# A change to a kernel

A Trainium2 kernel in raw Bass. Each change is traced through the code before it is run; then its result is given, and at the end why.

## The inputs

The reference program's inputs, by name, type and shape:

~~~text
x: float32 [32, 64, 128]
ctx_1024: float32 [32, 64, 128]
L0_xattn_Wq: float32 [128, 128]
L0_xattn_bq: float32 [128]
L0_xattn_Wk: float32 [128, 128]
L0_xattn_bk: float32 [128]
L0_xattn_Wv: float32 [128, 128]
L0_xattn_bv: float32 [128]
L0_xattn_Wo: float32 [128, 128]
L0_xattn_bo: float32 [128]
L0_ffn_router_w: float32 [8, 128]
L0_ffn_router_b: float32 [8]
L0_ffn_w1: float32 [8, 512, 128]
L0_ffn_b1: float32 [8, 512]
L0_ffn_w2: float32 [8, 128, 512]
L0_ffn_b2: float32 [8, 128]
L0_ffn_ln_w: float32 [128]
L0_ffn_ln_b: float32 [128]
~~~

## The kernel

This version passes the check below.

~~~python
from contextlib import ExitStack
import concourse.bass as bass
from concourse import mybir
ALU = mybir.AluOpType
ACT = mybir.ActivationFunctionType
AX = mybir.AxisListType
F32 = mybir.dt.float32
F16 = mybir.dt.float16
BF16 = mybir.dt.bfloat16
P = 128
D = 128
HEADS = 16
HD = D // HEADS
BATCH, SEQ = 32, 64
TOKENS = BATCH * SEQ
PAIRS = TOKENS // P
SLOTS = 3
STAGES = 4
EXPERTS = 8
FF = 512
FC = FF // P
BLOCKS = TOKENS // 512
BT = 512 // P
EPS_OUT = 1e-12
WARM = 10
CHUNK = 4
SCALE = float(HD) ** -0.5
EPS_IN = 1e-5
def attention(nc, x1, w_hi, w_lo, x, ctxT, w4, consts, bo, w_ffn):
    with ExitStack() as stack:
        def sb(name, shape, dt=F32):
            return stack.enter_context(nc.sbuf_tensor(name, shape, dt))
        def pb(name, shape, dt=F32):
            return stack.enter_context(nc.psum_tensor(name, shape, dt))
        def sem(name):
            return stack.enter_context(nc.semaphore(name))
        x_sb = sb("x_sb", [P, PAIRS, D])
        x_res = sb("x_res", [P, PAIRS, D])
        w_raw = sb("w_raw", [P, 2 * EXPERTS, 512])
        ctx_sb = [sb(f"ctx{i}", [P, P]) for i in range(SLOTS)]
        w = sb("w", [P, 4, D])
        cst = sb("cst", [P, P + 11])
        id32, mh, mm, b_col = cst[:, 0:P], cst[:, P:P + 4], cst[:, P + 4:P + 8], cst[:, P + 8:P + 11]
        bq_s = sb("bq_s", [P, 1])
        bo_row = sb("bo_row", [P, D])
        bv_mat = sb("bv_mat", [P, P])
        bvo = sb("bvo", [P, D])
        id16 = sb("id16", [P, P], F16)
        sel = sb("sel", [P, 4, 4, 96], F16)
        stats = sb("stats", [P, PAIRS, 6])
        mv = sb("mv", [P, PAIRS, 2])
        half = sb("half", [P, PAIRS])
        veps = sb("veps", [P, PAIRS])
        rstd = sb("rstd", [P, PAIRS])
        nmr = sb("nmr", [P, PAIRS])
        nmean = sb("nmean", [P, PAIRS])
        xh = [sb(f"xh{i}", [P, D]) for i in range(SLOTS)]
        xr = [sb(f"xr{i}", [P, D]) for i in range(SLOTS)]
        cols = [sb(f"cols{i}", [P, 2, P]) for i in range(SLOTS)]
        qk = [sb(f"qk{i}", [P, 2, P]) for i in range(SLOTS)]
        qk_hi = [sb(f"qk_hi{i}", [P, 2, P], F16) for i in range(SLOTS)]
        qk_lo = [sb(f"qk_lo{i}", [P, 2, P], F16) for i in range(SLOTS)]
        kbd = [sb(f"kbd{i}", [P, 4, P], F16) for i in range(SLOTS)]
        q_stack = [sb(f"q_stack{i}", [P, 4, P], F16) for i in range(SLOTS)]
        k_stack = [sb(f"k_stack{i}", [P, 4, P], F16) for i in range(SLOTS)]
        qbd = [sb(f"qbd{i}", [P, 4, 4, P], F16) for i in range(SLOTS)]
        vbd = [sb(f"vbd{i}", [P, 2, 8, 17]) for i in range(SLOTS)]
        nmax = [sb(f"nmax{i}", [P, 4, 32], F16) for i in range(SLOTS)]
        pT = [sb(f"pT{i}", [P, 4, 256]) for i in range(SLOTS)]
        rden = [sb(f"rden{i}", [P, 8, 2]) for i in range(SLOTS)]
        att = [sb(f"att{i}", [P, 8, 2, HD]) for i in range(SLOTS)]
        psS = pb("psS", [P, 2, 512])
        psT = pb("psT", [P, 2, 512])
        psR = [pb("psRq", [P, 4, P]), pb("psRk", [P, 4, P])]
        psA = pb("psA", [P, 512])
        psV = pb("psV", [P, 512])
        act_warm = sb("act_warm", [P, 1])
        warm = sb("warm", [P, 512], BF16)
        warm_ready = sem("warm_ready")
        x_in = [sem(f"x_in{c}") for c in range(PAIRS // CHUNK)]
        wraw_in = [sem(f"wraw_in{i}") for i in range(4)]
        hi_split = sem("hi_split")
        lo_split = sem("lo_split")
        ctx_in = sem("ctx_in")
        w_in = sem("w_in")
        c_in = sem("c_in")
        const_ready = sem("const_ready")
        pool_const = sem("pool_const")
        stats_raw = sem("stats_raw")
        stats_ready = sem("stats_ready")
        rs = sem("rs")
        bvo_ps = sem("bvo_ps")
        bvo_sb = sem("bvo_sb")
        res_ready = sem("res_ready")
        xh_ready = sem("xh_ready")
        xr_ready = sem("xr_ready")
        colsT = sem("colsT")
        cols_sb = sem("cols_sb")
        qkv_ps = sem("qkv_ps")
        qkv_sb = sem("qkv_sb")
        bd_ready = sem("bd_ready")
        s_ps = sem("s_ps")
        max_ready = sem("max_ready")
        mT_ps = sem("mT_ps")
        rep_ps = sem("rep_ps")
        rep_sb = sem("rep_sb")
        mT_sb = sem("mT_sb")
        qbd_ready = sem("qbd_ready")
        hi_ready = sem("hi_ready")
        t_ps = sem("t_ps")
        exp_ready = sem("exp_ready")
        pv_ps = sem("pv_ps")
        rden_ready = sem("rden_ready")
        att_ready = sem("att_ready")
        out_done = sem("out_done")
        x_t = x.rearrange("(t p) d -> p t d", p=P)
        block = stack.enter_context(nc.Block())
        def steps(engine, step):
            for v in range(STAGES):
                step(v, v)
            with engine.Fori(0, (PAIRS - STAGES) // SLOTS) as i:
                for k in range(SLOTS):
                    step(i * SLOTS + (STAGES + k), STAGES + k, True)
            for v in range(PAIRS, PAIRS + STAGES):
                step(v, v)
        def runs(v0, lag, steady):
            return steady or 0 <= v0 - lag < PAIRS
        @block.sync
        def _(sp):
            sp.dma_start(x_sb[:, 0:CHUNK, :], x_t[:, 0:CHUNK, :]).then_inc(x_in[0], 16)
            sp.dma_start(w[:], w4).then_inc(w_in, 16)
            sp.dma_start(ctx_sb[0][:], ctxT[:, 0:P]).then_inc(ctx_in, 16)
            for c in range(1, PAIRS // CHUNK):
                sp.dma_start(x_sb[:, c * CHUNK:(c + 1) * CHUNK, :],
                             x_t[:, c * CHUNK:(c + 1) * CHUNK, :]).then_inc(x_in[c], 16)
            for v in range(1, PAIRS):
                sp.wait_ge(ctx_in, 16 * v)
                if v >= SLOTS:
                    sp.wait_ge(qkv_ps, v - SLOTS + 1)
                sp.dma_start(ctx_sb[v % SLOTS][:], ctxT[:, v * P:(v + 1) * P]).then_inc(ctx_in, 16)
                if v == 2:
                    for i in range(4):
                        sp.dma_start(w_raw[:, 4 * i:4 * i + 4, :], w_ffn[:, 4 * i:4 * i + 4, :]).then_inc(wraw_in[i], 16)
        @block.gpsimd
        def _(pool):
            g = nc.gpsimd
            g.memset(half[:], -0.5).then_inc(pool_const, 1)
            for i in range(SLOTS):
                g.memset(vbd[i][:], 0.0).then_inc(pool_const, 1)
                g.memset(nmax[i][:], 0.0).then_inc(pool_const, 1)
            pool.wait_ge(pool_const, 1 + 2 * SLOTS)
            for i in range(SLOTS):
                g.memset(k_stack[i][96:P], 1.0).then_inc(pool_const, 1)
            pool.wait_ge(pool_const, 1 + 3 * SLOTS)
            for i in range(SLOTS):
                for b in range(2):
                    g.memset(vbd[i][64 * b:64 * b + 64, b, :, 16:17], 1.0).then_inc(pool_const, 1)
            pool.wait_ge(pool_const, 1 + 5 * SLOTS)
            def rstd_of(c):
                t = slice(c * CHUNK, (c + 1) * CHUNK)
                pool.wait_ge(stats_ready, (c + 1) * CHUNK)
                g.tensor_scalar(veps[:, t], mv[:, t, 1], EPS_IN, 1.0, ALU.add, ALU.mult).then_inc(rs, 1)
                g.tensor_scalar(nmean[:, t], mv[:, t, 0], -1.0, 1.0, ALU.mult, ALU.mult).then_inc(rs, 1)
                pool.wait_ge(rs, 4 * c + 2)
                g.tensor_tensor(rstd[:, t], veps[:, t], half[:, t], ALU.pow).then_inc(rs, 1)
                pool.wait_ge(rs, 4 * c + 3)
                g.tensor_tensor(nmr[:, t], nmean[:, t], rstd[:, t], ALU.mult).then_inc(rs, 1)
                pool.wait_ge(rs, 4 * c + 4)
            def normalise(v, s, reused):
                at = bass.ds(v, 1)
                g.tensor_tensor(xr[s][:], x_sb[:, at, :].rearrange("p a d -> p (a d)"),
                                rstd[:, at].to_broadcast([P, D]), ALU.mult).then_inc(xr_ready, 1)
                if reused:
                    pool.wait_ge(colsT, v - (SLOTS - 1))
                    pool.nop()
                pool.wait_ge(xr_ready, v + 1)
                pool.nop()
                g.tensor_tensor(xh[s][:], xr[s][:], nmr[:, at].to_broadcast([P, D]), ALU.add).then_inc(xh_ready, 1)
            def residual(v):
                at = bass.ds(v, 1)
                g.tensor_tensor(x_res[:, at, :].rearrange("p a d -> p (a d)"),
                                x_sb[:, at, :].rearrange("p a d -> p (a d)"), bvo[:], ALU.add).then_inc(res_ready, 1)
            def low_part(v):
                at = bass.ds(v, 1)
                pool.wait_ge(hi_split, v + 1)
                pool.nop()
                g.tensor_tensor(w_lo[:, at, :].rearrange("p a d -> p (a d)"),
                                w_raw[:, at, :].rearrange("p a d -> p (a d)"),
                                w_hi[:, at, :].rearrange("p a d -> p (a d)"), ALU.subtract).then_inc(lo_split, 1)
            rstd_of(0)
            for v in range(SLOTS):
                normalise(v, v, False)
            for c in range(1, PAIRS // CHUNK):
                rstd_of(c)
            normalise(SLOTS, 0, True)
            pool.wait_ge(bvo_sb, 1)
            with pool.Fori(0, (PAIRS - STAGES) // SLOTS) as i:
                for k in range(SLOTS):
                    residual(i * SLOTS + k)
                    normalise(i * SLOTS + (STAGES + k), (STAGES + k) % SLOTS, True)
                    low_part(i * SLOTS + k)
            for v in range(PAIRS - STAGES, PAIRS):
                residual(v)
                low_part(v)
        @block.vector
        def _(dve):
            v_ = nc.vector
            v_.memset(warm[:], 0.0).then_inc(warm_ready, 1)
            def chunk_stats(c):
                dve.wait_ge(x_in[c], 16)
                for t in range(c * CHUNK, (c + 1) * CHUNK):
                    v_.bn_stats(stats[:, t, :], x_sb[:, t, :]).then_inc(stats_raw, 1)
                for t in range(c * CHUNK, (c + 1) * CHUNK):
                    dve.wait_ge(stats_raw, t + 1)
                    v_.bn_aggr(mv[:, t, :], stats[:, t, :]).then_inc(stats_ready, 1)
            chunk_stats(0)
            dve.wait_ge(c_in, 32)
            v_.tensor_copy(id16[:], id32).then_inc(const_ready, 1)
            v_.memset(sel[:], 0.0).then_inc(const_ready, 1)
            v_.memset(bv_mat[:], 1.0).then_inc(const_ready, 1)
            v_.tensor_scalar(bq_s[:], b_col[:, 0:1], SCALE, None, ALU.mult).then_inc(const_ready, 1)
            dve.wait_ge(const_ready, 4)
            for i, blocks in enumerate(((0, 2), (1,), (0, 1), (2,))):
                for k in blocks:
                    v_.tensor_copy(sel[:, i, :, 32 * k:32 * k + 32],
                                   id16[:].rearrange("p (g c) -> p g c", g=4)).then_inc(const_ready, 1)
            v_.tensor_scalar(bv_mat[:], bv_mat[:], b_col[:, 2:3], None, ALU.mult).then_inc(const_ready, 1)
            dve.wait_ge(bvo_ps, 1)
            v_.tensor_tensor(bvo[:], psV[:, 0:D], bo_row[:], ALU.add).then_inc(bvo_sb, 1)
            for c in range(1, PAIRS // CHUNK):
                chunk_stats(c)
            def step(v, v0, steady=False):
                s = v0 % SLOTS
                s1, s2, s3 = (v0 - 1) % SLOTS, (v0 - 2) % SLOTS, (v0 - 3) % SLOTS
                def largest(h):
                    dve.wait_ge(s_ps, 2 * v - 1 + h)
                    v_.tensor_reduce(nmax[s1][:, 2 * h:2 * h + 2, 0:4],
                                     psS[:, :, 0:256].rearrange("p g (h k) -> p g h k", h=4),
                                     AX.X, ALU.max, negate=True).then_inc(max_ready, 1)
                if runs(v0, 1, steady):
                    largest(0)
                if runs(v0, 2, steady):
                    dve.wait_ge(mT_sb, v - 1)
                    for j in range(4):
                        last = v_.tensor_scalar(qbd[s2][:, :, j, :], q_stack[s2][:], mm[:, j:j + 1], None, ALU.mult)
                    last.then_inc(qbd_ready, 1)
                if runs(v0, 3, steady) or runs(v0, 4, steady):
                    dve.wait_ge(pv_ps, v - 2)
                if runs(v0, 3, steady):
                    pv = psV[:, P:P + 272].rearrange("p (h b c) -> p h b c", h=8, b=2)
                    v_.reciprocal(rden[s3][:], pv[:, :, :, 16]).then_inc(rden_ready, 1)
                if runs(v0, 4, steady):
                    dve.wait_ge(res_ready, v - 3)
                    t = bass.ds(v - 4, 1)
                    v_.tensor_tensor(x1[:, t, :].rearrange("p a d -> p (a d)"), psV[:, 0:D],
                                     x_res[:, t, :].rearrange("p a d -> p (a d)"), ALU.add).then_inc(out_done, 1)
                if runs(v0, 3, steady):
                    dve.wait_ge(rden_ready, v - 2)
                    for h2 in range(2):
                        r = slice(64 * h2, 64 * h2 + 64)
                        for b in range(2):
                            last = v_.tensor_tensor(att[s3][64 * b:64 * b + 64, :, h2, :],
                                                    pv[r, :, b, 8 * h2:8 * h2 + 8],
                                                    rden[s3][r, :, b:b + 1].to_broadcast([64, 8, 8]), ALU.mult)
                    last.then_inc(att_ready, 1)
                if runs(v0, 0, steady):
                    dve.wait_ge(qkv_sb, v + 1)
                    v_.tensor_copy(qk_hi[s][:], qk[s][:]).then_inc(hi_ready, 1)
                    dve.wait_ge(hi_ready, v + 1)
                    v_.tensor_tensor(qk_lo[s][:], qk[s][:], qk_hi[s][:], ALU.subtract)
                    for j in range(4):
                        last = v_.tensor_scalar(kbd[s][:, j, :], qk_hi[s][:, 1, :], mh[:, j:j + 1], None, ALU.mult)
                    last.then_inc(bd_ready, 1)
                if runs(v0, 1, steady):
                    largest(1)
            dve.wait_ge(pool_const, 1 + 5 * SLOTS)
            steps(dve, step)
        @block.scalar
        def _(act):
            a = nc.scalar
            a.dma_start(cst[:], consts).then_inc(c_in, 16)
            a.dma_start(bo_row[:], bo.to_broadcast([P, D])).then_inc(c_in, 16)
            act.wait_ge(pool_const, 1)
            a.activation(act_warm[:], half[:, 0:1], ACT.Exp)
            act.wait_ge(c_in, 32)
            act.wait_ge(const_ready, 11)
            act.wait_ge(pool_const, 1 + 5 * SLOTS)
            for i in range(4):
                act.wait_ge(wraw_in[i], 16)
            def step(v, v0, steady=False):
                s, s1, s2 = v0 % SLOTS, (v0 - 1) % SLOTS, (v0 - 2) % SLOTS
                first, last = runs(v0, 0, steady), runs(v0, 4, steady)
                if first or last:
                    act.wait_ge(colsT, v + 1)
                    c0, c1 = (0 if first else 1), (2 if last else 1)
                    a.copy(cols[s][:, c0:c1, :], psA[:, c0 * P:c1 * P]).then_inc(cols_sb, 1)
                if runs(v0, 1, steady):
                    act.wait_ge(rep_ps, v)
                    a.copy(q_stack[s1][0:96], psR[0][0:96])
                    a.copy(k_stack[s1][0:96], psR[1][0:96]).then_inc(rep_sb, 1)
                if runs(v0, 2, steady):
                    act.wait_ge(mT_ps, v - 1)
                    a.copy(q_stack[s2][96:P], psR[0][96:P].rearrange("p g q -> p (g q)")[:, 0:256].bitcast(F16)
                           .rearrange("p (g q) -> p g q", g=4)).then_inc(mT_sb, 1)
                if first:
                    act.wait_ge(qkv_ps, v + 1)
                    a.activation(qk[s][:, 1, :], psA[:, P:2 * P], ACT.Identity, bias=b_col[:, 1:2])
                    a.activation(qk[s][:, 0, :], psA[:, 0:P], ACT.Identity, bias=bq_s[:, 0:1], scale=SCALE)
                    for b in range(2):
                        r = slice(64 * b, 64 * b + 64)
                        ins = a.copy(vbd[s][r, b, :, 0:16],
                                     psA[r, 2 * P:3 * P].rearrange("p (h c) -> p h c", h=8))
                    ins.then_inc(qkv_sb, 1)
                if runs(v0, 2, steady):
                    act.wait_ge(t_ps, v - 1)
                    a.activation(pT[s2][:].rearrange("p g q -> p (g q)"), psT[:].rearrange("p a q -> p (a q)"),
                                 ACT.Exp).then_inc(exp_ready, 1)
                if runs(v0, 3, steady):
                    at = bass.ds(v - 3, 1)
                    a.copy(w_hi[:, at, :].rearrange("p a d -> p (a d)"),
                           w_raw[:, at, :].rearrange("p a d -> p (a d)")).then_inc(hi_split, 1)
            steps(act, step)
        @block.tensor
        def _(pe):
            t_ = nc.tensor
            pe.wait_ge(warm_ready, 1)
            for _ in range(WARM):
                t_.matmul(psS[:, 0, :], warm[:, 0:P], warm[:], start=True, stop=True)
            pe.wait_ge(w_in, 16)
            pe.wait_ge(const_ready, 11)
            t_.matmul(psV[:, 0:D], bv_mat[:], w[:, 3, :], start=True, stop=True).then_inc(bvo_ps, 1)
            def scores(v, v0, h):
                s1 = (v0 - 1) % SLOTS
                if h == 0:
                    pe.wait_ge(bd_ready, v)
                if v0 > 1 or h:
                    pe.wait_ge(max_ready, 2 * v - 2 + h)
                for gl in range(2):
                    g0 = 32 * (2 * h + gl)
                    for b in range(2):
                        c = slice(64 * b, 64 * b + 64)
                        last = t_.matmul(psS[c, gl, 0:256], qk_hi[s1][g0:g0 + 32, 0, c],
                                         kbd[s1][g0:g0 + 32, :, c], start=True, stop=True)
                last.then_inc(s_ps, 1)
            def step(v, v0, steady=False):
                s, s1, s2, s3, s4 = (v0 % SLOTS, (v0 - 1) % SLOTS, (v0 - 2) % SLOTS, (v0 - 3) % SLOTS,
                                     (v0 - 4) % SLOTS)
                if runs(v0, 0, steady) or runs(v0, 4, steady):
                    if v0 > 0 and runs(v0, 1, steady):
                        pe.wait_ge(qkv_sb, v)
                    if not runs(v0, 1, steady) and v0 > PAIRS:
                        pe.wait_ge(cols_sb, v)
                    if runs(v0, 0, steady):
                        pe.wait_ge(xh_ready, v + 1)
                        last = t_.transpose(psA[:, 0:P], xh[s][:], id32)
                    if runs(v0, 4, steady):
                        pe.wait_ge(att_ready, v - 3)
                        last = t_.transpose(psA[:, P:2 * P], att[s4][:].rearrange("p h b c -> p (h b c)"), id32)
                    last.then_inc(colsT, 1)
                if runs(v0, 1, steady):
                    scores(v, v0, 0)
                    if v0 > 1:
                        pe.wait_ge(rep_sb, v - 1)
                    for i in range(2):
                        for g in range(4):
                            t_.matmul(psR[i][0:96, g, :], sel[:, 2 * i, g, :], qk_hi[s1][:, i, :],
                                      start=True, stop=False)
                            last = t_.matmul(psR[i][0:96, g, :], sel[:, 2 * i + 1, g, :], qk_lo[s1][:, i, :],
                                             start=False, stop=True)
                    last.then_inc(rep_ps, 1)
                if runs(v0, 2, steady):
                    pe.wait_ge(max_ready, 2 * v - 2)
                    if v0 > 2:
                        pe.wait_ge(mT_sb, v - 2)
                    mT = psR[0][96:P].rearrange("p g q -> p (g q)")[:, 0:256].bitcast(F16)
                    for g in range(4):
                        last = t_.transpose(mT[:, P * g:P * g + P], nmax[s2][:, g, :], id16[:])
                    last.then_inc(mT_ps, 1)
                if runs(v0, 3, steady):
                    pe.wait_ge(exp_ready, v - 2)
                    if v0 > 3:
                        pe.wait_ge(att_ready, v - 3)
                    for hp in range(8):
                        last = t_.matmul(psV[:, P + 34 * hp:P + 34 * hp + 34],
                                         pT[s3][:, hp // 2, P * (hp % 2):P * (hp % 2) + P],
                                         vbd[s3][:, :, hp, :], start=True, stop=True)
                if runs(v0, 4, steady):
                    pe.wait_ge(cols_sb, v + 1)
                    last = t_.matmul(psV[:, 0:P], cols[s][:, 1, :], w[:, 3, :], start=True, stop=True)
                if runs(v0, 3, steady) or runs(v0, 4, steady):
                    last.then_inc(pv_ps, 1)
                if runs(v0, 0, steady):
                    pe.wait_ge(cols_sb, v + 1)
                    pe.wait_ge(ctx_in, 16 * v + 16)
                    t_.matmul(psA[:, 0:P], w[:, 0, :], cols[s][:, 0, :], start=True, stop=True)
                    t_.matmul(psA[:, P:2 * P], w[:, 1, :], ctx_sb[s][:], start=True, stop=True)
                    t_.matmul(psA[:, 2 * P:3 * P], ctx_sb[s][:], w[:, 2, :], start=True, stop=True).then_inc(qkv_ps, 1)
                if runs(v0, 1, steady):
                    scores(v, v0, 1)
                if runs(v0, 2, steady):
                    pe.wait_ge(qbd_ready, v - 1)
                    if v0 > 2:
                        pe.wait_ge(exp_ready, v - 2)
                    for g in range(4):
                        for b in range(2):
                            c = slice(64 * b, 64 * b + 64)
                            last = t_.matmul(psT[c, g // 2, 256 * (g % 2):256 * (g % 2) + 256],
                                             k_stack[s2][:, g, c], qbd[s2][:, g, :, c], start=True, stop=True)
                    last.then_inc(t_ps, 1)
            steps(pe, step)
def experts(nc, x1, w_hi, w_lo, rows, cols, b1, b2, out):
    with ExitStack() as stack:
        def sb(name, shape, dt=F32):
            return stack.enter_context(nc.sbuf_tensor(name, shape, dt))
        def pb(name, shape, dt=F32):
            return stack.enter_context(nc.psum_tensor(name, shape, dt))
        def sem(name):
            return stack.enter_context(nc.semaphore(name))
        row_sb = sb("row_sb", [P, 2 * D + 2 * EXPERTS])
        ln_w, ln_b = row_sb[:, 0:D], row_sb[:, D:2 * D]
        r_b, iota = row_sb[:, 2 * D:2 * D + EXPERTS], row_sb[:, 2 * D + EXPERTS:]
        col_sb = sb("col_sb", [P, P + EXPERTS])
        id32, r_w = col_sb[:, 0:P], col_sb[:, P:]
        b1_sb = sb("b1_sb", [P, EXPERTS, FC])
        b1_now = sb("b1_now", [P, FC])
        b2_sb = sb("b2_sb", [EXPERTS, D])
        half = sb("f_half", [P, PAIRS])
        mraw = sb("mraw", [P, PAIRS, 6])
        mv = sb("f_mv", [P, PAIRS, 2])
        veps = sb("f_veps", [P, PAIRS])
        rstd = sb("f_rstd", [P, PAIRS])
        oraw = sb("oraw", [P, PAIRS, 6])
        omv = sb("omv", [P, PAIRS, 2])
        oveps = sb("oveps", [P, PAIRS])
        orstd = sb("orstd", [P, PAIRS])
        acc = sb("acc", [P, PAIRS, D])
        xT = sb("xT", [P, TOKENS])
        xT_hi = sb("xT_hi", [P, TOKENS], F16)
        xT_lo = sb("xT_lo", [P, TOKENS], F16)
        logits = sb("logits", [P, PAIRS, EXPERTS])
        top = sb("top", [P, PAIRS, 8])
        top_i = sb("top_i", [P, PAIRS, 8], mybir.dt.uint32)
        top_f = sb("top_f", [P, PAIRS, 2])
        gap = sb("gap", [P, PAIRS])
        ratio = sb("ratio", [P, PAIRS])
        denom = sb("denom", [P, PAIRS])
        wt = sb("wt", [P, PAIRS, 2])
        one_hot = [sb(f"one_hot{i}", [P, PAIRS, EXPERTS]) for i in range(2)]
        cw = sb("cw", [P, PAIRS, EXPERTS])
        cwT = sb("cwT", [EXPERTS, TOKENS])
        h = [sb(f"h{i}", [P, FC, 512]) for i in range(2)]
        h_hi = [sb(f"h_hi{i}", [P, FC, 512], F16) for i in range(2)]
        h_lo = [sb(f"h_lo{i}", [P, FC, 512], F16) for i in range(2)]
        res = sb("res", [P, BT, D])
        psH = pb("psH", [P, FC, 512])
        psY = pb("psY", [P, 2, BT, D])
        psL = pb("psL", [P, PAIRS, EXPERTS])
        psC = pb("psC", [EXPERTS, 4 * P])
        row_in = sem("row_in")
        col_in = sem("col_in")
        bias_in = sem("bias_in")
        bias_set = sem("bias_set")
        half_set = sem("half_set")
        raw_done = sem("raw_done")
        mv_ready = sem("mv_ready")
        veps_ready = sem("veps_ready")
        rstd_ready = sem("f_rstd_ready")
        x2_ready = sem("x2_ready")
        x2T_ps = sem("x2T_ps")
        xT_ready = sem("xT_ready")
        xhi_ready = sem("xhi_ready")
        xlo_ready = sem("xlo_ready")
        logits_ps = sem("logits_ps")
        route = sem("route")
        gap_ready = sem("gap_ready")
        ratio_ready = sem("ratio_ready")
        cw_ready = sem("cw_ready")
        cwT_ps = sem("cwT_ps")
        cwT_ready = sem("cwT_ready")
        b2_ps = sem("b2_ps")
        b2_used = sem("b2_used")
        h_ps = sem("h_ps")
        gelu_ready = sem("gelu_ready")
        hhi_ready = sem("hhi_ready")
        split_ready = sem("split_ready")
        y_ps = sem("y_ps")
        y_added = sem("y_added")
        oraw_done = sem("oraw_done")
        omv_ready = sem("omv_ready")
        oveps_ready = sem("oveps_ready")
        orstd_ready = sem("orstd_ready")
        fin_done = sem("fin_done")
        x1b_ready = sem("x1b_ready")
        y_out = sem("y_out")
        stored = sem("stored")
        def tile(a, t):
            return a[:, t, :]
        block = stack.enter_context(nc.Block())
        @block.sync
        def _(sp):
            sp.dma_start(col_sb[:], cols).then_inc(col_in, 16)
            sp.dma_start(row_sb[:], rows.to_broadcast([P, 2 * D + 2 * EXPERTS])).then_inc(row_in, 16)
            sp.dma_start(b1_sb[:], b1).then_inc(bias_in, 16)
            sp.dma_start(b2_sb[:], b2).then_inc(bias_in, 16)
            out_t = out.rearrange("(t p) d -> p t d", p=P)
            for k in range(BLOCKS):
                sp.wait_ge(y_out, BT * (k + 1))
                sp.dma_start(out_t[:, BT * k:BT * k + BT, :], x1[:, BT * k:BT * k + BT, :]).then_inc(stored, 16)
            sp.wait_ge(stored, 16 * BLOCKS)
        @block.gpsimd
        def _(pool):
            g = nc.gpsimd
            g.memset(half[:], -0.5).then_inc(half_set, 1)
            for k in range(BLOCKS):
                t = slice(BT * k, BT * k + BT)
                pool.wait_ge(mv_ready, BT * (k + 1))
                g.tensor_scalar(veps[:, t], mv[:, t, 1], EPS_IN, 1.0, ALU.add, ALU.mult).then_inc(veps_ready, 1)
                pool.wait_ge(half_set, 1)
                pool.wait_ge(veps_ready, k + 1)
                g.tensor_tensor(rstd[:, t], veps[:, t], half[:, t], ALU.pow).then_inc(rstd_ready, 1)
            pool.wait_ge(row_in, 16)
            pool.wait_ge(x2_ready, PAIRS)
            for t in range(PAIRS):
                g.tensor_tensor(tile(x1, t), tile(x1, t), ln_b, ALU.add).then_inc(x1b_ready, 1)
            for k in range(BLOCKS):
                t = slice(BT * k, BT * k + BT)
                pool.wait_ge(omv_ready, BT * (k + 1))
                g.tensor_scalar(oveps[:, t], omv[:, t, 1], EPS_OUT, 1.0, ALU.add, ALU.mult).then_inc(oveps_ready, 1)
                pool.wait_ge(oveps_ready, k + 1)
                g.tensor_tensor(orstd[:, t], oveps[:, t], half[:, t], ALU.pow).then_inc(orstd_ready, 1)
        @block.vector
        def _(dve):
            v = nc.vector
            def split_x(k):
                dve.wait_ge(xT_ready, k + 1)
                c = slice(512 * k, 512 * k + 512)
                v.tensor_copy(xT_hi[:, c], xT[:, c]).then_inc(xhi_ready, 1)
                dve.wait_ge(xhi_ready, k + 1)
                v.tensor_tensor(xT_lo[:, c], xT[:, c], xT_hi[:, c], ALU.subtract).then_inc(xlo_ready, 1)
            for t in range(PAIRS):
                v.bn_stats(mraw[:, t, :], tile(x1, t)).then_inc(raw_done, 1)
            for t in range(PAIRS):
                dve.wait_ge(raw_done, t + 1)
                v.bn_aggr(mv[:, t, :], mraw[:, t, :]).then_inc(mv_ready, 1)
            for k in range(BLOCKS):
                dve.wait_ge(rstd_ready, k + 1)
                for t in range(BT * k, BT * k + BT):
                    v.tensor_scalar(tile(acc, t), tile(x1, t), mv[:, t, 0:1], rstd[:, t:t + 1],
                                    ALU.subtract, ALU.mult).then_inc(x2_ready, 1)
                if k:
                    split_x(k - 1)
            split_x(BLOCKS - 1)
            dve.wait_ge(row_in, 16)
            dve.wait_ge(logits_ps, BLOCKS)
            v.tensor_tensor(logits[:], psL[:], r_b.unsqueeze(1).to_broadcast([P, PAIRS, EXPERTS]),
                            ALU.add).then_inc(route, 1)
            dve.wait_ge(route, 1)
            for t in range(PAIRS):
                v.max(top[:, t, :], logits[:, t, :]).then_inc(route, 1)
            for t in range(PAIRS):
                dve.wait_ge(route, 2 + t)
                v.max_index(top_i[:, t, :], top[:, t, :], logits[:, t, :]).then_inc(route, 1)
            n = 1 + 2 * PAIRS
            v.tensor_tensor(gap[:], top[:, :, 1], top[:, :, 0], ALU.subtract).then_inc(gap_ready, 1)
            dve.wait_ge(route, n)
            v.tensor_copy(top_f[:], top_i[:, :, 0:2]).then_inc(route, 1)
            dve.wait_ge(route, n + 1)
            for i in range(2):
                v.tensor_tensor(one_hot[i][:], top_f[:, :, i:i + 1].to_broadcast([P, PAIRS, EXPERTS]),
                                iota.unsqueeze(1).to_broadcast([P, PAIRS, EXPERTS]), ALU.is_equal).then_inc(route, 1)
            dve.wait_ge(ratio_ready, 1)
            v.tensor_scalar(denom[:], ratio[:], 1.0, None, ALU.add).then_inc(route, 1)
            dve.wait_ge(route, n + 4)
            v.reciprocal(wt[:, :, 0], denom[:]).then_inc(route, 1)
            dve.wait_ge(route, n + 5)
            v.tensor_tensor(wt[:, :, 1], wt[:, :, 0], ratio[:], ALU.mult).then_inc(route, 1)
            dve.wait_ge(route, n + 6)
            for i in range(2):
                v.tensor_tensor(one_hot[i][:], one_hot[i][:], wt[:, :, i:i + 1].to_broadcast([P, PAIRS, EXPERTS]),
                                ALU.mult).then_inc(route, 1)
            dve.wait_ge(route, n + 8)
            v.tensor_tensor(cw[:], one_hot[0][:], one_hot[1][:], ALU.add).then_inc(cw_ready, 1)
            for k in range(BLOCKS):
                dve.wait_ge(b2_ps, k + 1)
                v.tensor_tensor(acc[:, BT * k:BT * k + BT, :], acc[:, BT * k:BT * k + BT, :], psY[:, k % 2],
                                ALU.add).then_inc(b2_used, 1)
            def split(item, k):
                for c in range(FC):
                    dve.wait_ge(gelu_ready, item * FC + (c + 1))
                    if k > 1 or not isinstance(item, int) or item > 1:
                        if c == 0:
                            dve.wait_ge(y_ps, item - 1)
                    v.tensor_copy(h_hi[k % 2][:, c, :], h[k % 2][:, c, :]).then_inc(hhi_ready, 1)
                    dve.wait_ge(hhi_ready, item * FC + (c + 1))
                    v.tensor_tensor(h_lo[k % 2][:, c, :], h[k % 2][:, c, :], h_hi[k % 2][:, c, :],
                                    ALU.subtract).then_inc(split_ready, 1)
            def add(item, e, k):
                dve.wait_ge(y_ps, item + 1)
                for t in range(BT * k, BT * k + BT):
                    last = v.scalar_tensor_tensor(tile(acc, t), psY[:, k % 2, t % BT, :],
                                                  cw[:, t, bass.ds(e, 1)], tile(acc, t), ALU.mult, ALU.add)
                last.then_inc(y_added, 1)
            for k in range(BLOCKS):
                split(k, k)
                if k:
                    add(k - 1, 0, k - 1)
                else:
                    dve.wait_ge(b2_used, BLOCKS)
            with dve.Fori(1, EXPERTS) as e:
                for k in range(BLOCKS):
                    split(e * BLOCKS + k, k + 2)
                    dve.wait_ge(y_added, e * BLOCKS + (k - 1))
                    add(e * BLOCKS + (k - 1), e - 1 if k == 0 else e, (k - 1) % BLOCKS)
            add(EXPERTS * BLOCKS - 1, EXPERTS - 1, BLOCKS - 1)
            dve.wait_ge(y_added, EXPERTS * BLOCKS)
            for t in range(PAIRS):
                v.bn_stats(oraw[:, t, :], tile(acc, t)).then_inc(oraw_done, 1)
            for t in range(PAIRS):
                dve.wait_ge(oraw_done, t + 1)
                v.bn_aggr(omv[:, t, :], oraw[:, t, :]).then_inc(omv_ready, 1)
            dve.wait_ge(x1b_ready, PAIRS)
            m = 0
            for k in range(BLOCKS):
                dve.wait_ge(orstd_ready, k + 1)
                for t in range(BT * k, BT * k + BT):
                    v.tensor_scalar(tile(acc, t), tile(acc, t), omv[:, t, 0:1], orstd[:, t:t + 1],
                                    ALU.subtract, ALU.mult).then_inc(fin_done, 1)
                for t in range(BT * k, BT * k + BT):
                    dve.wait_ge(fin_done, 2 * BT * k + t % BT + 1)
                    v.tensor_tensor(tile(acc, t), tile(acc, t), ln_w, ALU.mult).then_inc(fin_done, 1)
                for t in range(BT * k, BT * k + BT):
                    dve.wait_ge(fin_done, 2 * BT * k + BT + t % BT + 1)
                    v.tensor_tensor(tile(x1, t), tile(x1, t), tile(acc, t), ALU.add).then_inc(y_out, 1)
        @block.scalar
        def _(act):
            a = nc.scalar
            for k in range(BLOCKS):
                act.wait_ge(x2T_ps, k + 1)
                a.copy(xT[:, 512 * k:512 * k + 512], psH[:, k, :]).then_inc(xT_ready, 1)
            act.wait_ge(gap_ready, 1)
            a.activation(ratio[:], gap[:], ACT.Exp).then_inc(ratio_ready, 1)
            for k in range(BLOCKS):
                act.wait_ge(cwT_ps, k + 1)
                a.copy(cwT[:, 512 * k:512 * k + 512], psC[:]).then_inc(cwT_ready, 1)
            act.wait_ge(bias_in, 32)
            def gelu(item, e, k, reused):
                if k == 0:
                    if not isinstance(e, int):
                        act.wait_ge(gelu_ready, item * FC)
                    a.copy(b1_now[:], b1_sb[:, bass.ds(e, 1), :].rearrange("p a c -> p (a c)")).then_inc(bias_set, 1)
                    act.wait_ge(bias_set, e + 1)
                for c in range(FC):
                    act.wait_ge(h_ps, item * FC + (c + 1))
                    if reused:
                        act.wait_ge(split_ready, (item - 2) * FC + (c + 1))
                    a.activation(h[k % 2][:, c, :], psH[:, c, :], ACT.Gelu,
                                 bias=b1_now[:, c:c + 1]).then_inc(gelu_ready, 1)
            for k in range(BLOCKS):
                gelu(k, 0, k, k >= 2)
            with act.Fori(1, EXPERTS) as e:
                for k in range(BLOCKS):
                    gelu(e * BLOCKS + k, e, k, True)
        @block.tensor
        def _(pe):
            t_ = nc.tensor
            pe.wait_ge(col_in, 16)
            for k in range(BLOCKS + 1):
                if k < BLOCKS:
                    for t in range(BT * k, BT * k + BT):
                        pe.wait_ge(x2_ready, t + 1)
                        last = t_.transpose(psH[:, k, P * (t % BT):P * (t % BT) + P], tile(acc, t), id32)
                    last.then_inc(x2T_ps, 1)
                if k > 0:
                    pe.wait_ge(xT_ready, k)
                    for t in range(BT * k - BT, BT * k):
                        last = t_.matmul(psL[:, t, :], xT[:, P * t:P * t + P], r_w, start=True, stop=True)
                    last.then_inc(logits_ps, 1)
            pe.wait_ge(cw_ready, 1)
            pe.wait_ge(bias_in, 32)
            for k in range(BLOCKS):
                if k:
                    pe.wait_ge(cwT_ready, k)
                for t in range(BT * k, BT * k + BT):
                    last = t_.transpose(psC[:, P * (t % BT):P * (t % BT) + P], cw[:, t, :], id32)
                last.then_inc(cwT_ps, 1)
                pe.wait_ge(cwT_ready, k + 1)
                if k >= 2:
                    pe.wait_ge(b2_used, k - 1)
                for t in range(BT * k, BT * k + BT):
                    last = t_.matmul(psY[:, k % 2, t % BT, :], cwT[:, P * t:P * t + P], b2_sb[:], start=True, stop=True)
                last.then_inc(b2_ps, 1)
            def hidden(item, e, k, first):
                tok = slice(512 * k, 512 * k + 512)
                for c in range(FC):
                    if not first:
                        pe.wait_ge(gelu_ready, (item - 1) * FC + (c + 1))
                    w1_hi = w_hi[:, bass.ds(2 * e, 1), P * c:P * c + P].rearrange("p a f -> p (a f)")
                    w1_lo = w_lo[:, bass.ds(2 * e, 1), P * c:P * c + P].rearrange("p a f -> p (a f)")
                    t_.matmul(psH[:, c, :], w1_hi, xT_hi[:, tok], start=True, stop=False)
                    t_.matmul(psH[:, c, :], w1_hi, xT_lo[:, tok], start=False, stop=False)
                    t_.matmul(psH[:, c, :], w1_lo, xT_hi[:, tok], start=False, stop=True).then_inc(h_ps, 1)
            def output(item, e, k, reused):
                if reused:
                    pe.wait_ge(y_added, item - 1)
                for t in range(BT):
                    r = slice(P * t, P * t + P)
                    for c in range(FC):
                        if t == 0:
                            pe.wait_ge(split_ready, item * FC + (c + 1))
                        w2_hi = w_hi[:, bass.ds(2 * e + 1, 1), P * c:P * c + P].rearrange("p a f -> p (a f)")
                        w2_lo = w_lo[:, bass.ds(2 * e + 1, 1), P * c:P * c + P].rearrange("p a f -> p (a f)")
                        y = psY[:, k % 2, t, :]
                        t_.matmul(y, h_hi[k % 2][:, c, r], w2_hi, start=c == 0, stop=False)
                        t_.matmul(y, h_hi[k % 2][:, c, r], w2_lo, start=False, stop=False)
                        last = t_.matmul(y, h_lo[k % 2][:, c, r], w2_hi, start=False, stop=c == FC - 1)
                last.then_inc(y_ps, 1)
            pe.wait_ge(xlo_ready, BLOCKS)
            for k in range(BLOCKS):
                hidden(k, 0, k, k == 0)
                if k == 1:
                    pe.wait_ge(b2_used, BLOCKS)
                if k:
                    output(k - 1, 0, k - 1, k > 2)
            with pe.Fori(1, EXPERTS) as e:
                for k in range(BLOCKS):
                    hidden(e * BLOCKS + k, e, k, False)
                    output(e * BLOCKS + (k - 1), e - 1 if k == 0 else e, (k - 1) % BLOCKS, True)
            output(EXPERTS * BLOCKS - 1, EXPERTS - 1, BLOCKS - 1, True)
def xattn_moe_kernel(nc, x, ctxT, w4, consts, bo, w_ffn, rows, cols, b1, b2, out):
    with ExitStack() as stack:
        x1 = stack.enter_context(nc.sbuf_tensor("x1", [P, PAIRS, D], F32))
        w_hi = stack.enter_context(nc.sbuf_tensor("w_hi", [P, 2 * EXPERTS, 512], F16))
        w_lo = stack.enter_context(nc.sbuf_tensor("w_lo", [P, 2 * EXPERTS, 512], F16))
        attention(nc, x1, w_hi, w_lo, x, ctxT, w4, consts, bo, w_ffn)
        experts(nc, x1, w_hi, w_lo, rows, cols, b1, b2, out)
def kernel(**inputs):
    import numpy as np
    import concourse.bacc as bacc
    from concourse.bass_utils import run_bass_kernel_spmd
    d = {name: np.asarray(a) for name, a in inputs.items()}
    att = {name: d["L0_xattn_" + name] for name in ("Wq", "Wk", "Wv", "Wo", "bq", "bk", "bv", "bo")}
    ffn = {name: d["L0_ffn_" + name] for name in
           ("router_w", "router_b", "w1", "b1", "w2", "b2", "ln_w", "ln_b")}
    p = np.arange(P)
    eye = np.eye(P, dtype=np.float32)
    own_group = ((p[:, None] // HD) % 4 == np.arange(4)).astype(np.float32)
    own_row = (np.where(p[:, None] < 96, (p[:, None] // HD) % 4, p[:, None] - 96) == np.arange(4)).astype(np.float32)
    w1 = ffn["w1"].transpose(2, 0, 1)
    w2 = ffn["w2"].transpose(2, 0, 1).reshape(FC, P, EXPERTS, D).transpose(1, 2, 0, 3).reshape(P, EXPERTS, FF)
    arrays = {
        "x_rows": d["x"].reshape(TOKENS, D),
        "ctxT": d["ctx_1024"].reshape(TOKENS, D).T,
        "w4": np.stack([att[name].T for name in ("Wq", "Wk", "Wv", "Wo")], 1),
        "consts": np.concatenate([eye, own_group, own_row] + [att[b].reshape(D, 1) for b in ("bq", "bk", "bv")], 1),
        "bo": att["bo"].reshape(1, D),
        "w_ffn": np.stack([w1, w2], 2).reshape(P, 2 * EXPERTS, FF),
        "rows": np.concatenate([ffn["ln_w"], ffn["ln_b"], ffn["router_b"],
                                np.arange(EXPERTS, dtype=np.float32)]).reshape(1, -1),
        "cols": np.concatenate([eye, ffn["router_w"].T], 1),
        "b1": ffn["b1"].reshape(EXPERTS, FC, P).transpose(2, 0, 1),
        "b2": ffn["b2"],
    }
    arrays = {name: np.ascontiguousarray(a) for name, a in arrays.items()}
    nc = bacc.Bacc("TRN2", target_bir_lowering=False, num_devices=1)
    args = [nc.dram_tensor(name, a.shape, mybir.dt.from_np(a.dtype), kind="ExternalInput").ap()
            for name, a in arrays.items()]
    out = nc.dram_tensor("out", (TOKENS, D), F32, kind="ExternalOutput").ap()
    xattn_moe_kernel(nc, *args, out)
    r = run_bass_kernel_spmd(nc, [arrays], core_ids=[0])
    return r.results[0]["out"].reshape(BATCH, SEQ, D)
~~~

## The check

Each version is built for the chip and then run in the instruction-level simulator with its race detector on. The run must end, and the outputs must be finite and agree with the reference within bounds. A version can fail by a data race, a semaphore race, a deadlock, NaN or inf, wrong values, a read of memory that it has not written, or a refusal by the build. The simulator fills memory that was never written with NaN and refuses most reads of bytes that still belong to an earlier tile.

## Change 1, to the kernel above

~~~diff
--- before.py
+++ after.py
@@ -94,10 +94,14 @@
         res_ready = sem("res_ready")
         xh_ready = sem("xh_ready")
         xr_ready = sem("xr_ready")
-        colsT = sem("colsT")
-        cols_sb = sem("cols_sb")
+        xT_ps = sem("xT_ps")
+        xT_sb = sem("xT_sb")
+        attT_ps = sem("attT_ps")
+        attT_sb = sem("attT_sb")
+        lo_ready = sem("lo_ready")
         qkv_ps = sem("qkv_ps")
-        qkv_sb = sem("qkv_sb")
+        qk_sb = sem("qk_sb")
+        v_sb = sem("v_sb")
         bd_ready = sem("bd_ready")
         s_ps = sem("s_ps")
         max_ready = sem("max_ready")
@@ -171,7 +175,7 @@
                 g.tensor_tensor(xr[s][:], x_sb[:, at, :].rearrange("p a d -> p (a d)"),
                                 rstd[:, at].to_broadcast([P, D]), ALU.mult).then_inc(xr_ready, 1)
                 if reused:
-                    pool.wait_ge(colsT, v - (SLOTS - 1))
+                    pool.wait_ge(xT_ps, v - (SLOTS - 1))
                     pool.nop()
                 pool.wait_ge(xr_ready, v + 1)
                 pool.nop()
@@ -239,11 +243,20 @@
                                      AX.X, ALU.max, negate=True).then_inc(max_ready, 1)
                 if runs(v0, 1, steady):
                     largest(0)
+                if runs(v0, 0, steady):
+                    dve.wait_ge(qk_sb, v + 1)
+                    v_.tensor_copy(qk_hi[s][:], qk[s][:]).then_inc(hi_ready, 1)
                 if runs(v0, 2, steady):
                     dve.wait_ge(mT_sb, v - 1)
                     for j in range(4):
                         last = v_.tensor_scalar(qbd[s2][:, :, j, :], q_stack[s2][:], mm[:, j:j + 1], None, ALU.mult)
                     last.then_inc(qbd_ready, 1)
+                if runs(v0, 0, steady):
+                    dve.wait_ge(hi_ready, v + 1)
+                    v_.tensor_tensor(qk_lo[s][:], qk[s][:], qk_hi[s][:], ALU.subtract).then_inc(lo_ready, 1)
+                    for j in range(4):
+                        last = v_.tensor_scalar(kbd[s][:, j, :], qk_hi[s][:, 1, :], mh[:, j:j + 1], None, ALU.mult)
+                    last.then_inc(bd_ready, 1)
                 if runs(v0, 3, steady) or runs(v0, 4, steady):
                     dve.wait_ge(pv_ps, v - 2)
                 if runs(v0, 3, steady):
@@ -263,14 +276,6 @@
                                                     pv[r, :, b, 8 * h2:8 * h2 + 8],
                                                     rden[s3][r, :, b:b + 1].to_broadcast([64, 8, 8]), ALU.mult)
                     last.then_inc(att_ready, 1)
-                if runs(v0, 0, steady):
-                    dve.wait_ge(qkv_sb, v + 1)
-                    v_.tensor_copy(qk_hi[s][:], qk[s][:]).then_inc(hi_ready, 1)
-                    dve.wait_ge(hi_ready, v + 1)
-                    v_.tensor_tensor(qk_lo[s][:], qk[s][:], qk_hi[s][:], ALU.subtract)
-                    for j in range(4):
-                        last = v_.tensor_scalar(kbd[s][:, j, :], qk_hi[s][:, 1, :], mh[:, j:j + 1], None, ALU.mult)
-                    last.then_inc(bd_ready, 1)
                 if runs(v0, 1, steady):
                     largest(1)
             dve.wait_ge(pool_const, 1 + 5 * SLOTS)
@@ -289,28 +294,33 @@
                 act.wait_ge(wraw_in[i], 16)
             def step(v, v0, steady=False):
                 s, s1, s2 = v0 % SLOTS, (v0 - 1) % SLOTS, (v0 - 2) % SLOTS
-                first, last = runs(v0, 0, steady), runs(v0, 4, steady)
-                if first or last:
-                    act.wait_ge(colsT, v + 1)
-                    c0, c1 = (0 if first else 1), (2 if last else 1)
-                    a.copy(cols[s][:, c0:c1, :], psA[:, c0 * P:c1 * P]).then_inc(cols_sb, 1)
+                if runs(v0, 0, steady):
+                    act.wait_ge(xT_ps, v + 1)
+                    a.copy(cols[s][:, 0, :], psA[:, 0:P]).then_inc(xT_sb, 1)
                 if runs(v0, 1, steady):
                     act.wait_ge(rep_ps, v)
                     a.copy(q_stack[s1][0:96], psR[0][0:96])
                     a.copy(k_stack[s1][0:96], psR[1][0:96]).then_inc(rep_sb, 1)
+                if runs(v0, 0, steady):
+                    act.wait_ge(qkv_ps, v + 1)
+                    a.activation(qk[s][:, 1, :], psA[:, P:2 * P], ACT.Identity, bias=b_col[:, 1:2])
+                    a.activation(qk[s][:, 0, :], psA[:, 0:P], ACT.Identity, bias=bq_s[:, 0:1],
+                                 scale=SCALE).then_inc(qk_sb, 1)
                 if runs(v0, 2, steady):
                     act.wait_ge(mT_ps, v - 1)
                     a.copy(q_stack[s2][96:P], psR[0][96:P].rearrange("p g q -> p (g q)")[:, 0:256].bitcast(F16)
                            .rearrange("p (g q) -> p g q", g=4)).then_inc(mT_sb, 1)
-                if first:
-                    act.wait_ge(qkv_ps, v + 1)
-                    a.activation(qk[s][:, 1, :], psA[:, P:2 * P], ACT.Identity, bias=b_col[:, 1:2])
-                    a.activation(qk[s][:, 0, :], psA[:, 0:P], ACT.Identity, bias=bq_s[:, 0:1], scale=SCALE)
+                if runs(v0, 4, steady):
+                    act.wait_ge(attT_ps, v - 3)
+                    a.copy(cols[(v0 - 4) % SLOTS][:, 1, :], psA[:, 3 * P:4 * P]).then_inc(attT_sb, 1)
+                if runs(v0, 0, steady):
+                    if v0 >= SLOTS:
+                        act.wait_ge(pv_ps, v - 2)
                     for b in range(2):
                         r = slice(64 * b, 64 * b + 64)
                         ins = a.copy(vbd[s][r, b, :, 0:16],
                                      psA[r, 2 * P:3 * P].rearrange("p (h c) -> p h c", h=8))
-                    ins.then_inc(qkv_sb, 1)
+                    ins.then_inc(v_sb, 1)
                 if runs(v0, 2, steady):
                     act.wait_ge(t_ps, v - 1)
                     a.activation(pT[s2][:].rearrange("p g q -> p (g q)"), psT[:].rearrange("p a q -> p (a q)"),
@@ -345,20 +355,13 @@
             def step(v, v0, steady=False):
                 s, s1, s2, s3, s4 = (v0 % SLOTS, (v0 - 1) % SLOTS, (v0 - 2) % SLOTS, (v0 - 3) % SLOTS,
                                      (v0 - 4) % SLOTS)
-                if runs(v0, 0, steady) or runs(v0, 4, steady):
-                    if v0 > 0 and runs(v0, 1, steady):
-                        pe.wait_ge(qkv_sb, v)
-                    if not runs(v0, 1, steady) and v0 > PAIRS:
-                        pe.wait_ge(cols_sb, v)
-                    if runs(v0, 0, steady):
-                        pe.wait_ge(xh_ready, v + 1)
-                        last = t_.transpose(psA[:, 0:P], xh[s][:], id32)
-                    if runs(v0, 4, steady):
-                        pe.wait_ge(att_ready, v - 3)
-                        last = t_.transpose(psA[:, P:2 * P], att[s4][:].rearrange("p h b c -> p (h b c)"), id32)
-                    last.then_inc(colsT, 1)
+                if runs(v0, 0, steady):
+                    if v0 > 0:
+                        pe.wait_ge(v_sb, v)
+                    pe.wait_ge(xh_ready, v + 1)
+                    t_.transpose(psA[:, 0:P], xh[s][:], id32).then_inc(xT_ps, 1)
                 if runs(v0, 1, steady):
-                    scores(v, v0, 0)
+                    pe.wait_ge(lo_ready, v)
                     if v0 > 1:
                         pe.wait_ge(rep_sb, v - 1)
                     for i in range(2):
@@ -368,6 +371,12 @@
                             last = t_.matmul(psR[i][0:96, g, :], sel[:, 2 * i + 1, g, :], qk_lo[s1][:, i, :],
                                              start=False, stop=True)
                     last.then_inc(rep_ps, 1)
+                if runs(v0, 0, steady):
+                    pe.wait_ge(xT_sb, v + 1)
+                    pe.wait_ge(ctx_in, 16 * v + 16)
+                    t_.matmul(psA[:, 0:P], w[:, 0, :], cols[s][:, 0, :], start=True, stop=True)
+                    t_.matmul(psA[:, P:2 * P], w[:, 1, :], ctx_sb[s][:], start=True, stop=True)
+                    t_.matmul(psA[:, 2 * P:3 * P], ctx_sb[s][:], w[:, 2, :], start=True, stop=True).then_inc(qkv_ps, 1)
                 if runs(v0, 2, steady):
                     pe.wait_ge(max_ready, 2 * v - 2)
                     if v0 > 2:
@@ -376,25 +385,31 @@
                     for g in range(4):
                         last = t_.transpose(mT[:, P * g:P * g + P], nmax[s2][:, g, :], id16[:])
                     last.then_inc(mT_ps, 1)
+                if runs(v0, 1, steady):
+                    scores(v, v0, 0)
+                if runs(v0, 4, steady):
+                    pe.wait_ge(att_ready, v - 3)
+                    if runs(v0, 0, steady):
+                        pe.wait_ge(qk_sb, v + 1)
+                    else:
+                        pe.wait_ge(v_sb, PAIRS)
+                    if v0 > 4:
+                        pe.wait_ge(attT_sb, v - 4)
+                    t_.transpose(psA[:, 3 * P:4 * P], att[s4][:].rearrange("p h b c -> p (h b c)"),
+                                 id32).then_inc(attT_ps, 1)
                 if runs(v0, 3, steady):
                     pe.wait_ge(exp_ready, v - 2)
-                    if v0 > 3:
+                    if v0 > 3 and not runs(v0, 4, steady):
                         pe.wait_ge(att_ready, v - 3)
                     for hp in range(8):
                         last = t_.matmul(psV[:, P + 34 * hp:P + 34 * hp + 34],
                                          pT[s3][:, hp // 2, P * (hp % 2):P * (hp % 2) + P],
                                          vbd[s3][:, :, hp, :], start=True, stop=True)
                 if runs(v0, 4, steady):
-                    pe.wait_ge(cols_sb, v + 1)
-                    last = t_.matmul(psV[:, 0:P], cols[s][:, 1, :], w[:, 3, :], start=True, stop=True)
+                    pe.wait_ge(attT_sb, v - 3)
+                    last = t_.matmul(psV[:, 0:P], cols[s4][:, 1, :], w[:, 3, :], start=True, stop=True)
                 if runs(v0, 3, steady) or runs(v0, 4, steady):
                     last.then_inc(pv_ps, 1)
-                if runs(v0, 0, steady):
-                    pe.wait_ge(cols_sb, v + 1)
-                    pe.wait_ge(ctx_in, 16 * v + 16)
-                    t_.matmul(psA[:, 0:P], w[:, 0, :], cols[s][:, 0, :], start=True, stop=True)
-                    t_.matmul(psA[:, P:2 * P], w[:, 1, :], ctx_sb[s][:], start=True, stop=True)
-                    t_.matmul(psA[:, 2 * P:3 * P], ctx_sb[s][:], w[:, 2, :], start=True, stop=True).then_inc(qkv_ps, 1)
                 if runs(v0, 1, steady):
                     scores(v, v0, 1)
                 if runs(v0, 2, steady):
~~~

### Trace

1. Diff inventory.
- Semaphores: colsT, cols_sb and qkv_sb go. xT_ps, xT_sb, attT_ps, attT_sb, lo_ready, qk_sb and v_sb come, net +4.
- Pool: xh reuse waits on xT_ps.
- DVE: the qk_hi copy moves after largest(0). The qk_lo/kbd work moves after qbd, and qk_lo now increments lo_ready.
- ACT: the merged cols copy is split. The q/k evacuation (qk_sb) moves before the mT copy, and the attT copy reads psA[:,3P:4P]. The v copies gain a pv_ps wait and increment v_sb.
- PE: the order is xT transpose, rep, q/k/v, mT, scores 0, attT into psA columns 384:512, PV, O, scores 1, T. O reads cols[s4].

2. Legality and space. psA is [P,512] fp32, one 2 KiB bank; columns 384:512 fit. The banks are 2+2+2+1+1 = 8, unchanged, and no SBUF tensor is added. About four more semaphores stay below the 256 on the core, of which some are reserved. The name "xT_sb" is a semaphore here and experts uses "xT" and "x2T_ps", so no name repeats. The attT transpose is fp32 with id32, as before.

3. Counts. xT_ps, xT_sb, qkv_ps, qk_sb, v_sb, lo_ready and bd_ready each reach v+1 in step v (0..15). attT_ps and attT_sb reach v-3 in steps 4..19. pv_ps reaches v-2 in steps 3..19. s_ps and max_ready reach 2v-1 and then 2v. Each of these has one incrementing engine. Every wait matches: O waits attT_sb v-3, ACT waits attT_ps v-3, the rep matmuls wait lo_ready v.

4. Does any cycle form? Step v = 7. PE waits v_sb 7 (ACT step 6) and transposes. Rep waits lo_ready 7 (DVE step 6) and rep_sb 6. q/k/v wait xT_sb 8, which ACT gives first in its step. ACT takes rep_ps 7, qkv_ps 8, gives qk_sb 8. PE mT waits max_ready 12 and mT_sb 5, both from step 6 or earlier. Scores 0 gives s_ps 13; DVE gives max_ready 13. attT waits att_ready 4 (DVE step 6) and qk_sb 8. ACT passes mT_ps 6, then attT_ps 4, and gives attT_sb 4. PV needs exp_ready 5 (step 6), O needs attT_sb 4, and pv_ps 5 follows. ACT's new wait pv_ps 5 is then met and v_sb 8 follows. Scores 1 waits max_ready 13, already given. T waits qbd_ready 6, for which DVE needs qk_sb 8 and mT_sb 6, both met. t_ps 6 releases exp. No cycle.

5. First trips. v=0: PE transposes, ACT gives xT_sb 1, PE gives qkv_ps 1, ACT gives qk_sb 1 and v_sb 1, DVE gives hi, lo_ready 1 and bd_ready 1. v=1: rep waits lo_ready 1; scores 0 has no max wait. v=3: ACT waits pv_ps 1. PV at step 3 needs exp_ready 1 from step 2, while attT is absent on both engines. The trip closes.

6. Tail. Step 16: no xT. attT waits v_sb 16, given by ACT in step 15, and att_ready 13 from DVE step 15. Step 19: att_ready 16 comes from DVE step 18, O gives pv_ps 17, and DVE waits 17. Complete.

7. Is psA ever touched by PE and ACT together? The Trainium skill's PSUM page says two engines on one bank and quadrant collide even on disjoint columns, so attT beside unread v matters. PE's attT waits "pe.wait_ge(qk_sb, v + 1)", so the q and k reads are over. ACT's next reads psR[0][96:P] for mT, and it touches psA only after "act.wait_ge(attT_ps, v - 3)". The v reads come after that on ACT. The next PE write to psA is xT of step v+1, behind v_sb v+1. Between xT_ps and the q/k/v matmuls, xT_sb separates the engines; between them and the evacuation, qkv_ps does. Bank psA alternates cleanly.

8. Does attT's start clear spoil v? First_mm clears bits, not data, and no psA matmul accumulates, so v's data remains.

9. "if v0 > 4" is false for v0=4 in the loop, so v=7, 10 and 13 skip attT_sb v-4. Is the attT region then overwritten early? PE's own O in step v-1 waited attT_sb v-4, which is the same value. Step 4 has no earlier tenant. Harmless.

10. vbd[s] at step v replaces pair v-3, which PV reads in this same step v. ACT now writes v after "act.wait_ge(pv_ps, v - 2)", which step v's PV/O increments. For v0=4..6 the Python test is true. PV of pair v-3 reads vbd behind v_sb; for pair 15 (step 18) PE waited v_sb 16 in step 16.

11. Slots written earlier by DVE. qk_hi, qk_lo and kbd of slot v%3 held pair v-3, last read by PE in step v-2 (s_ps up to 2v-4). largest(0) of step v has waited s_ps 2v-1, so all three reads are complete; matmuls complete in program order by the tensor-engine page. The hi_ready wait precedes the qk_lo and kbd reads of qk_hi. qk[s] on ACT replaces pair v-3, whose DVE readers precede lo_ready v, behind the rep_ps v that ACT waited for.

12. PE rep reads qk_lo: previously bd_ready covered it, now lo_ready does. Scores still wait bd_ready. ACT writes q_stack[s1] after rep_ps v. Pair v-4's qbd read is in DVE step v-2, before lo_ready v. k_stack pair v-4 was read by T in step v-2, before rep on PE.

13. psR: rep at step v waits rep_sb v-1. The mT read of step v-1 lies in quadrant 3 and precedes qbd_ready v-2, which PE awaited in T of step v-1. mT beside ACT's read of rows 0:96 uses another quadrant, which the PSUM page reports clean.

14. psV: PV and O at step v must follow DVE's reads of step v-1. The att_ready v-3 wait now sits in attT for steps 4..19; at step 3 only bvo was read, long before bd_ready 1. att[s3] replaces pair v-6, transposed in step v-2, behind pv_ps v-2.

15. cols: half 1 of slot (v-4)%3 is written behind attT_ps v-3, later on PE than the O read of pair v-7 in step v-3. Half 0 follows xT_ps v+1, after the q matmul of step v-3. Steady indices (v0-4)%3 = 0,1,2 match v = 3i+4+k.

16. Pool: xT_ps v-2 covers the transpose of pair v-3, the old xh tenant. The ctx slots rest on qkv_ps as before. hi_split is unchanged and low_part(j) follows normalise(j+4), so xh is never held up.

17. Weighing. The riskiest access is the attT transpose into the psA bank while v is still unread; the qk_sb wait and ACT's later attT_ps wait close it. The vbd overwrite is closed by pv_ps v-2. No deadlock, unordered access or wrong slot appears, so the version is expected to pass.

Verdict before the run: it passes the check (chance of passing: 92 in 100).

### Result

The version passed the check.

## Why change 1 passed

A near version failed with a data race:

~~~text
RaceCondition: Single-core race (core 0)
WRITE(vbd0) without proper synchronization with prior op READ(vbd0) which is PE instruction #112, but this WRITE is only synchronized with PE instructions through #103.
Prior Instruction I-988 :  PE Matmult wait:S[exp_ready]>=1 out=[dt.float32@psV_set+128:[[512, 128], [1, 34]]] in=[dt.float32@vbd0_set:[[272, 128], [136, 2], [1, 17]], dt.float32@pT0_set:[[1024, 128], [1, 128]]] start_tensor_calc=True stop_tensor_calc=True tile_size=(128, 128) tile_position=(0, 0) 
Current Instruction I-707 : ACT TensorCopy out=[dt.float32@vbd0_set:[[272, 64], [17, 8], [1, 16]]] in=[dt.float32@psA_set+256:[[512, 64], [1, 128]]] 
~~~

From that version to this one (the hunks that bear on the fault; 4 others are left out):

~~~diff
--- before.py
+++ after.py
@@ -304,10 +305,6 @@
                     act.wait_ge(qkv_ps, v + 1)
                     a.activation(qk[s][:, 1, :], psA[:, P:2 * P], ACT.Identity, bias=b_col[:, 1:2])
-                    a.activation(qk[s][:, 0, :], psA[:, 0:P], ACT.Identity, bias=bq_s[:, 0:1], scale=SCALE)
-                    for b in range(2):
-                        r = slice(64 * b, 64 * b + 64)
-                        ins = a.copy(vbd[s][r, b, :, 0:16],
-                                     psA[r, 2 * P:3 * P].rearrange("p (h c) -> p h c", h=8))
-                    ins.then_inc(qkv_sb, 1)
+                    a.activation(qk[s][:, 0, :], psA[:, 0:P], ACT.Identity, bias=bq_s[:, 0:1],
+                                 scale=SCALE).then_inc(qk_sb, 1)
                 if runs(v0, 2, steady):
                     act.wait_ge(mT_ps, v - 1)
@@ -317,4 +314,12 @@
                     act.wait_ge(attT_ps, v - 3)
                     a.copy(cols[(v0 - 4) % SLOTS][:, 1, :], psA[:, 3 * P:4 * P]).then_inc(attT_sb, 1)
+                if runs(v0, 0, steady):
+                    if v0 >= SLOTS:
+                        act.wait_ge(pv_ps, v - 2)
+                    for b in range(2):
+                        r = slice(64 * b, 64 * b + 64)
+                        ins = a.copy(vbd[s][r, b, :, 0:16],
+                                     psA[r, 2 * P:3 * P].rearrange("p (h c) -> p h c", h=8))
+                    ins.then_inc(v_sb, 1)
                 if runs(v0, 2, steady):
                     act.wait_ge(t_ps, v - 1)
~~~

The change moves the q/k/v matmuls ahead of PV on PE. In the old order, PV of pair v-3 stood before those matmuls. ACT's `act.wait_ge(qkv_ps, v + 1)` therefore also covered PV's read of `vbd[s3]`, the same slot as `vbd[s]`. In the new order, `qkv_ps` reaches v+1 before that read.

The line that restores the order is `act.wait_ge(pv_ps, v - 2)`, placed before the v copies. PE makes that increment on the last matmul of PV/O in step v. The tensor-engine page says matmuls complete in program order, so it covers every PV read.

The near version copied v straight after the q/k evacuation, behind `qkv_ps` only. Its message names that pair: a PE read of `vbd0` with `exp_ready>=1`, which is step 3 reading pair 0, and an ACT copy from `psA` column 256 into `vbd0`. ACT was ordered only through PE #103, while the read is #112. #103 is likely the last v matmul.

Delaying v closes no cycle. Step v's PV/O needs `exp_ready` v-2 and `attT_sb` v-3, and ACT gives both before its v copies. PE's next need of v is `pe.wait_ge(v_sb, v)` in the following step. The rule, that a slot's overwrite must be ordered after its last read, comes from the message and the code.

The trace in hindsight. The forecast was right. Step 10 decided it, and step 4 shows that the added wait does not deadlock.

Step 16 is false in "so xh is never held up". In the loop, `normalise` of pair j+5 queues behind `low_part(j)`, which waits for `hi_split` j+1 from ACT step j+3. That step needs xh only up to pair j+3, so the delay forms no cycle and the verdict stands.

The pass settles, for the simulator, the doubts over the `psA` bank, the skipped `attT_sb` wait at v = 7, 10 and 13, and the tail. It settles nothing about the chip. The trace named no second fault.

To carry over. When a producer's matmuls are moved ahead of another read on the same engine, check which slot reuses relied on that producer's semaphore to cover the read, and that another wait that covers the read, such as one on an increment of the reader or of a later matmul, replaces it without closing a cycle.
